# A change to a kernel

A Trainium2 kernel in Tile for eight cores. Each change is traced through the code before it is run; then its result is given, and at the end why.

## The inputs

From the reference program:

~~~python
kernel_name = 'mk_vit_tower_cls_d1_tok_img768_r4_6aee12'
~~~

The reference program's inputs, by name, type and shape, before any split over the cores:

~~~text
x: bfloat16 [64, 3, 224, 224]
cls_tok: bfloat16 [1, 1, 192]
L0_tok_ln1_g: bfloat16 [768]
L0_tok_ln1_b: bfloat16 [768]
L0_tok_W_proj: bfloat16 [768, 192]
L0_tok_b_proj: bfloat16 [192]
L0_tok_ln2_g: bfloat16 [192]
L0_tok_ln2_b: bfloat16 [192]
L0_tok_pos_embedding: bfloat16 [1, 197, 192]
L0_tok_cls_token: bfloat16 [1, 1, 192]
L0_attn_qkv_w: bfloat16 [2304, 192]
L0_attn_proj_w: bfloat16 [192, 768]
L0_attn_proj_b: bfloat16 [192]
L0_attn_tab_kv: bfloat16 [30, 64]
L0_attn_tab_kh: bfloat16 [30, 64]
L0_attn_tab_vv: bfloat16 [30, 64]
L0_attn_tab_vh: bfloat16 [30, 64]
L0_ffn_w_fc_sh: bfloat16 [192, 192]
L0_ffn_w_proj_sh: bfloat16 [192, 192]
L0_ffn_w1: bfloat16 [8, 192, 192]
L0_ffn_w2: bfloat16 [8, 192, 192]
L0_ffn_router_w: bfloat16 [8, 192]
L0_ffn_balance_bias: bfloat16 [8]
~~~

## The kernel

This version passes the check below.

~~~python
import numpy as np
import ml_dtypes
import concourse.bass as bass
import concourse.tile as tile
from concourse import mybir
BF = mybir.dt.bfloat16
FH = mybir.dt.float16
F32 = mybir.dt.float32
I32 = mybir.dt.int32
U32 = mybir.dt.uint32
ALU = mybir.AluOpType
ACT = mybir.ActivationFunctionType
AX = mybir.AxisListType
EPS = 1e-5
NI = 8
N = 198
T = NI * N
D = 192
H = 12
QT = 99
SCALE = 0.125
def input_shard_spec():
    return {"x": (("core_a", "core_b", "hbm"), None, None, None)}
def _consts():
    ident = np.eye(128, dtype=np.float32)
    t = np.arange(N)
    r = t - 1
    oh = np.zeros((29, N), np.float32)
    for a in range(15):
        oh[a] = (r // 14 == a) & (t >= 1)
    for a in range(14):
        oh[15 + a] = (r % 14 == a) & (t >= 1)
    ohv = np.concatenate([oh, np.ones((1, N), np.float32)], 0)
    return ident, oh, ohv.T.copy()
def kernel(tc, ins, outs):
    nc = tc.nc
    out = outs[0]
    bf = ml_dtypes.bfloat16
    ident_np, oh_np, ohv_np = _consts()
    ident_d = nc.inline_tensor(ident_np.astype(bf), name="c_ident")
    oh_d = nc.inline_tensor(np.concatenate([np.tile(oh_np, (1, 24)), np.zeros((35, 24 * N), np.float32)]).astype(bf), name="c_oh")
    zero_d = nc.inline_tensor(np.zeros((35, 9504), bf), name="c_zero")
    ohv_d = nc.inline_tensor(np.ascontiguousarray(np.broadcast_to(
        ohv_np.reshape(2, QT, 1, 30).transpose(1, 0, 2, 3), (QT, 2, H, 30))).reshape(QT, -1).astype(bf), name="c_ohv")
    iota_d = nc.inline_tensor(np.arange(8, dtype=np.float32).reshape(1, 8), name="c_iota")
    A = lambda name: ins[name][:]
    x = ins["x"][:]
    with tc.sbuf_pool(name="persist", bufs=1) as pp, \
            tc.tile_pool(name="dram", bufs=1, space=bass.MemoryType.DRAM) as dp, \
            tc.psum_pool(name="ps", bufs=1) as psp:
        def bank(shape, dt=F32):
            return psp.tile(shape, dt, tag="m", bufs=4, name="m")
        def bank2():
            return psp.tile([128, 2, 512], F32, tag="s", bufs=2, name="s")
        ident = pp.tile([128, 128], BF, name="ident")
        identh = pp.tile([128, 128], FH, name="identh")
        xT = pp.tile([128, 2, T], FH, name="xT")
        bigA = pp.tile([128, 10752], BF, name="bigA")
        bigB = pp.tile([112, 11520], BF, name="bigB")
        bigC = pp.tile([128, 6336], BF, name="bigC")
        OT = bigA[:, 0:6 * T].rearrange("p (t n) -> p t n", t=6)
        OTb = bigC[0:90].rearrange("p (t n) -> p t n", t=4)
        UT = pp.tile([128, 2, 2, 2, 180], BF, name="UT")
        Zt = bigB[0:90].rearrange("p (a g s d) -> p a g s d", a=2, g=2, s=15)
        pT = pp.tile([128, 6, D], BF, name="pT")
        w1s = pp.tile([96, 2, 8 * D], BF, name="w1s")
        wsh = pp.tile([96, 2, 256], BF, name="wsh")
        w2s = pp.tile([128, 12, D], BF, name="w2s")
        w2sh = pp.tile([128, 2, D], BF, name="w2sh")
        rwT = pp.tile([96, 2, 8], BF, name="rwT")
        idc = pp.tile([97, 2, 96], BF, name="idc")
        bb8 = pp.tile([QT, 8], BF, name="bb8")
        iota = pp.tile([QT, 8], F32, name="iota")
        ones = pp.tile([128, 128], BF, name="ones")
        nc.vector.memset(ones[:], 1.0)
        rl_all = pp.tile([QT, 16, 12], F32, name="rl_all")
        epst = pp.tile([128, 1], F32, name="epst")
        nc.vector.memset(epst[:], EPS)
        nc.scalar.preload_act_table_set("natural_log_exp_and_others")
        def rstd(dst, mv):
            np_ = dst.shape[0]
            nc.scalar.activation(dst, mv, ACT.Ln, bias=epst[0:np_])
            nc.scalar.activation(dst, dst, ACT.Exp, scale=-0.5)
        Bd = [dp.tile([15, H, T], BF, name=f"Bd{i}") for i in range(2)]
        Zd = [dp.tile([H, 30, D], BF, name=f"Zd{i}") for i in range(2)]
        h0D = dp.tile([NI, N, D], F32, name="h0D")
        cD = dp.tile([4, 8, 396], BF, name="cD")
        pb_pool = tc.sbuf_pool(name="pb", bufs=1)
        pbp = pb_pool.__enter__()
        wT = pbp.tile([128, 2, 2304], BF, name="wT")
        QQ = pbp.tile([128, 2 * H * 396], BF, name="QQ")
        Qs = [QQ[:, i * H * 396:(i + 1) * H * 396].rearrange("p (h n) -> p h n", h=H) for i in range(2)]
        Ks = [pbp.tile([128, H, 396], BF, name=f"K{i}") for i in range(2)]
        VV = pbp.tile([128, 3 * 2 * H * 94], BF, name="VV")
        Pt = [pbp.tile([128, 2, 396], BF, name=f"P{i}") for i in range(4)]
        Vs = [VV[:, i * 2 * H * 94:(i + 1) * 2 * H * 94].rearrange("p (t h d) -> p t h d", t=2, h=H) for i in range(3)]
        with tc.sbuf_pool(name="pa", bufs=1) as pa:
            img = bigA[0:112].rearrange("p (c f) -> p c f", c=3)
            W = bigC[:, 3456:4608].rearrange("p (a c d) -> p a c d", a=2, c=3)
            g1 = pa.tile([128, 2, 3], BF, name="g1")
            b1 = pa.tile([128, 2, 3], BF, name="b1")
            bp = pa.tile([1, D], BF, name="bp")
            def load_img(c):
                nc.sync.dma_start(out=img[:, c], in_=x[:, c].rearrange("b (h p) w -> b h (p w)", h=14))
            load_img(0)
            nc.scalar.dma_start(out=ident[:], in_=ident_d[:])
            nc.sync.dma_start(out=W, in_=A("L0_tok_W_proj").rearrange("(a f c) d -> f a c d", a=2, c=3))
            nc.scalar.dma_start(out=g1[:], in_=A("L0_tok_ln1_g").rearrange("(a f c) -> f a c", a=2, c=3))
            nc.scalar.dma_start(out=b1[:], in_=A("L0_tok_ln1_b").rearrange("(a f c) -> f a c", a=2, c=3))
            nc.gpsimd.dma_start(out=bp[:], in_=A("L0_tok_b_proj").unsqueeze(0))
            load_img(1)
            load_img(2)
            b2 = pa.tile([112, D], BF, name="b2")
            nc.gpsimd.dma_start(out=b2[:], in_=A("L0_tok_ln2_b").partition_broadcast(112))
            g2 = pa.tile([112, D], BF, name="g2")
            nc.gpsimd.dma_start(out=g2[:], in_=A("L0_tok_ln2_g").partition_broadcast(112))
            pos = A("L0_tok_pos_embedding")
            cls = pa.tile([2, D], BF, name="cls")
            nc.gpsimd.dma_start(out=cls[0:1], in_=A("cls_tok")[0])
            nc.gpsimd.dma_start(out=cls[1:2], in_=A("L0_tok_cls_token")[0])
            cadd = pa.tile([2, D], BF, name="cadd")
            nc.vector.memset(cadd[:], 0.0)
            nc.gpsimd.dma_start(out=cadd[1:2], in_=pos[0, 0:1, :])
            tabs = pa.tile([60, 2, 64], BF, name="tabs")
            tabv = pa.tile([60, 2, 64], BF, name="tabv")
            for dst, kv, kh in ((tabs, "L0_attn_tab_kv", "L0_attn_tab_kh"), (tabv, "L0_attn_tab_vv", "L0_attn_tab_vh")):
                nc.gpsimd.dma_start(out=dst[0:30, 0], in_=A(kv))
                nc.gpsimd.dma_start(out=dst[30:60, 0], in_=A(kh))
            t0 = pa.tile([96, 2, 64], BF, name="t0")
            nc.gpsimd.dma_start(out=t0[:, 0], in_=A("L0_attn_tab_vv")[0].partition_broadcast(96))
            nc.gpsimd.dma_start(out=t0[:, 1], in_=A("L0_attn_tab_vh")[0].partition_broadcast(96))
            pb = pa.tile([96, 2], BF, name="pb")
            nc.gpsimd.dma_start(out=pb[:], in_=A("L0_attn_proj_b").rearrange("(k p) -> p k", p=96))
            rwn = pa.tile([8, D], BF, name="rwn")
            nc.gpsimd.dma_start(out=rwn[:], in_=A("L0_ffn_router_w")[:, :])
            nc.gpsimd.dma_start(out=bb8[:], in_=A("L0_ffn_balance_bias").partition_broadcast(QT))
            nc.gpsimd.dma_start(out=iota[:], in_=iota_d[0].partition_broadcast(QT))
            posb = pa.tile([112, 14, D], BF, name="posb")
            nc.sync.dma_start(
                out=posb[:], in_=pos[0, 1:197, :].rearrange("(h w) d -> h (w d)", h=14).unsqueeze(0).to_broadcast([NI, 14, 14 * D]))
            qkvn = bigC[:, 0:3456].rearrange("p (t c) -> p t c", t=18)
            qv = A("L0_attn_qkv_w").rearrange("(t p) c -> p t c", p=128)
            for q in range(3):
                nc.sync.dma_start(out=qkvn[:, q * 6:q * 6 + 6], in_=qv[:, q * 6:q * 6 + 6])
            pwn = bigC[0:96, 4608:6144].rearrange("p (k e) -> p k e", k=2)
            nc.sync.dma_start(out=pwn, in_=A("L0_attn_proj_w").rearrange("(k p) e -> p k e", p=96))
            ohv = pa.tile([QT, 2, H, 30], BF, name="ohv")
            nc.sync.dma_start(out=ohv[:].rearrange("p t h a -> p (t h a)"), in_=ohv_d[:, :])
            nc.sync.dma_start(out=xT[96:128].bitcast(BF).rearrange("p k n -> p (k n)"), in_=zero_d[0:32, 0:2 * T])
            nc.sync.dma_start(out=wT[96:128].rearrange("p k n -> p (k n)"), in_=zero_d[0:32, 0:4608])
            for i in range(2):
                nc.sync.dma_start(out=Ks[i][64:128].rearrange("p h n -> p (h n)"), in_=oh_d[:, :])
            nc.vector.memset(wsh[:], 0.0)
            nc.vector.memset(w2sh[64:128, 1], 0.0)
            nc.vector.memset(UT[96:128], 0.0)
            for k in range(2):
                nc.sync.dma_start(out=w1s[:, k].rearrange("p (e h) -> p e h", e=8),
                                  in_=A("L0_ffn_w1").rearrange("e (k p) h -> k p e h", p=96)[k])
            nc.sync.dma_start(out=wsh[:, :, 0:D], in_=A("L0_ffn_w_fc_sh").rearrange("(k p) h -> p k h", p=96))
            nc.sync.dma_start(out=w2s[:], in_=A("L0_ffn_w2").rearrange("e h c -> (e h) c").rearrange("(m p) c -> p m c", p=128))
            nc.sync.dma_start(out=w2sh[:, 0], in_=A("L0_ffn_w_proj_sh")[0:128, :])
            nc.sync.dma_start(out=w2sh[0:64, 1], in_=A("L0_ffn_w_proj_sh")[128:192, :])
            jj = [(a, c) for c in range(3) for a in range(2)]
            Wg = pa.tile([128, 6, D], F32, name="Wg")
            Wgb = pa.tile([128, 6, D], FH, name="Wgb")
            Wc = pa.tile([128, 6, D + 1], FH, name="Wc")
            onesh = pa.tile([128, 128], FH, name="onesh")
            nc.vector.tensor_copy(onesh[:], ones[:])
            nc.gpsimd.memset(Wc[:, :, D:D + 1], 1.0)
            imv = img.rearrange("p c (y w q) -> p c w y q", y=16, q=16)
            imr = bigB[:, 0:10752].rearrange("p (w c f) -> p w c f", w=14, c=3)
            nc.vector.tensor_copy(imr[:, :, 0].rearrange("p w (y q) -> p w y q", q=16), imv[:, 0])
            nc.vector.tensor_copy(identh[:], ident[:])
            nc.vector.tensor_copy(imr[:, :, 1].rearrange("p w (y q) -> p w y q", q=16), imv[:, 1])
            nc.vector.tensor_copy(imr[:, :, 2].rearrange("p w (y q) -> p w y q", q=16), imv[:, 2])
            for j, (a, c) in enumerate(jj):
                nc.vector.tensor_scalar(Wg[:, j], W[:, a, c], g1[:, a, c:c + 1], None, ALU.mult)
            nc.scalar.copy(Wgb[:], Wg[:])
            bW = pa.tile([112, D], F32, name="bW")
            def fold():
                ps = bank([128, 512])
                for j in range(6):
                    nc.tensor.matmul(ps[:, 0:D], onesh[:], Wgb[:, j], start=j == 0, stop=j == 5)
                for j, (a, c) in enumerate(jj):
                    nc.tensor.matmul(ps[0:112, D:2 * D], b1[:, a, c:c + 1].to_broadcast([128, 112]), W[:, a, c], start=j == 0, stop=False)
                nc.tensor.matmul(ps[0:112, D:2 * D], ones[0:1, 0:112], bp[:], start=False, stop=True)
                nc.vector.tensor_copy(bW[:], ps[0:112, D:2 * D])
                for j in range(6):
                    nc.vector.scalar_tensor_tensor(Wc[:, j, 0:D], ps[:, 0:D], -1.0 / 768, Wg[:, j], ALU.mult, ALU.add)
            imf = imr.rearrange("p w c f -> p w (c f)")
            st1 = pa.tile([112, 14, 2, 6], F32, name="st1")
            mv1 = pa.tile([112, 14, 2], F32, name="mv1")
            Y = VV[0:112, 0:5376].bitcast(F32).rearrange("p (w d) -> p w d", w=14)
            st2 = pa.tile([112, 14, 6], F32, name="st2")
            mv2 = pa.tile([112, 14, 2], F32, name="mv2")
            st3 = pa.tile([112, 14, 6], F32, name="st3")
            mv3 = pa.tile([112, 14, 2], F32, name="mv3")
            rs1 = pa.tile([112, 14], F32, name="rs1")
            rs2 = pa.tile([112, 14], F32, name="rs2")
            rs3 = pa.tile([112, 14], F32, name="rs3")
            nm = pa.tile([112, 14], F32, name="nm")
            sq = pa.tile([112, 14], F32, name="sq")
            sx = pa.tile([112, 14], F32, name="sx")
            junk = pa.tile([112, 768], BF, name="junk")
            posf = QQ[0:112, 0:5376].bitcast(F32).rearrange("p (w d) -> p w d", w=14)
            xl = QQ[0:112, 5376:8064].bitcast(FH).rearrange("p (w d) -> p w d", w=14)
            nc.gpsimd.tensor_tensor(posf, posb[:], b2[:].unsqueeze(1).to_broadcast([112, 14, D]), ALU.add)
            for i in range(4):
                nc.gpsimd.memset(Pt[i][96:128], 0.0)
            xf_ = xT[:].rearrange("p k (i t) -> p k i t", i=NI)
            xv_ = xT[0:96].rearrange("p k (i t) -> p k i t", i=NI)
            groups = ((0, 4), (4, 8), (8, 12), (12, 14))
            pyvs = {}
            last = {}
            def after(f):
                with tc.issue_after(last["v"].ins), tc.issue_after(last["p"].ins):
                    f()
            def s1(g):
                w0, w1_ = groups[g]
                nw = w1_ - w0
                na = (1, 1, 3, 2)[g]
                py = bank2()
                pyv = pyvs[g] = py[0:112].rearrange("p a (b f) -> p (a b) f", b=2)
                xws = []
                def tr(w):
                    pt = bank([128, 6, 112], BF)
                    for j, (a, c) in enumerate(jj):
                        nc.tensor.transpose(pt[:, j], imr[:, w, c, a * 128:(a + 1) * 128], ident[0:112, 0:112])
                    xw = pa.tile([128, 6, 112], BF, name="xw", bufs=4)
                    nc.scalar.copy(xw[:], pt[:])
                    xws.append(xw)
                def mm(w):
                    for j in range(6):
                        last["p"] = nc.tensor.matmul(pyv[:, w - w0, 0:D + 1], xws[w - w0][:, j], Wc[:, j], start=j == 0, stop=j == 5)
                    if w - w0 >= na:
                        for a in range(2):
                            nc.vector.bn_stats(st1[:, w, a], imf[:, w, a * 384:(a + 1) * 384])
                        nc.vector.bn_aggr(mv1[:, w], st1[:, w].rearrange("p a s -> p (a s)"))
                    else:
                        nc.scalar.activation(junk[:], imf[:, w], ACT.Square, accum_out=sq[:, w:w + 1])
                tr(w0)
                tr(w0 + 1)
                if g == 0:
                    tr(w0 + 2)
                    tr(w0 + 3)
                    fold()
                for w in range(w0, w1_):
                    if g and w + 2 < w1_:
                        tr(w + 2)
                    mm(w)
                wa = slice(w0, w0 + na)
                nc.vector.tensor_scalar(sx[:, wa], pyv[:, 0:na, D], 1.0 / 768, None, ALU.mult)
                nc.vector.tensor_tensor(sx[:, wa], sx[:, wa], sx[:, wa], ALU.mult)
                last["v"] = nc.vector.scalar_tensor_tensor(mv1[:, wa, 1], sq[:, wa], 1.0 / 768, sx[:, wa], ALU.mult, ALU.subtract)
                rstd(rs1[:, w0:w1_], mv1[:, w0:w1_, 1])
            def s2(g):
                w0, w1_ = groups[g]
                ws = slice(w0, w1_)
                for w in range(w0, w1_):
                    nc.vector.scalar_tensor_tensor(Y[:, w], pyvs[g][:, w - w0, 0:D], rs1[:, w:w + 1], bW[:], ALU.mult, ALU.add)
                    nc.vector.bn_stats(st2[:, w], Y[:, w])
                    nc.vector.bn_aggr(mv2[:, w], st2[:, w])
                rstd(rs2[:, ws], mv2[:, ws, 1])
                if g < 2:
                    last["v"] = nc.vector.scalar_tensor_tensor(nm[:, ws], mv2[:, ws, 0], -1.0, rs2[:, ws], ALU.mult, ALU.mult)
                    for w in range(w0, w1_):
                        nc.scalar.activation(Y[:, w], Y[:, w], ACT.Identity, scale=rs2[:, w:w + 1], bias=nm[:, w:w + 1])
                    nc.gpsimd.tensor_tensor(Y[:, ws], Y[:, ws], g2[:].unsqueeze(1).to_broadcast([112, w1_ - w0, D]), ALU.mult)
                    nc.gpsimd.tensor_tensor(Y[:, ws], Y[:, ws], posf[:, ws], ALU.add)
                else:
                    for w in range(w0, w1_):
                        nc.vector.scalar_tensor_tensor(Y[:, w], Y[:, w], mv2[:, w, 0:1], g2[:], ALU.subtract, ALU.mult)
                        last["v"] = nc.vector.scalar_tensor_tensor(Y[:, w], Y[:, w], rs2[:, w:w + 1], posf[:, w], ALU.mult, ALU.add)
            def s3(g):
                w0, w1_ = groups[g]
                nw = w1_ - w0
                ws = slice(w0, w1_)
                for w in range(w0, w1_):
                    nc.vector.bn_stats(st3[:, w], Y[:, w])
                    nc.vector.bn_aggr(mv3[:, w], st3[:, w])
                rstd(rs3[:, ws], mv3[:, ws, 1])
                last["v"] = nc.vector.scalar_tensor_tensor(nm[:, ws], mv3[:, ws, 0], -1.0, rs3[:, ws], ALU.mult, ALU.mult)
                for w in range(w0, w1_):
                    nc.scalar.activation(xl[:, w], Y[:, w], ACT.Identity, scale=rs3[:, w:w + 1], bias=nm[:, w:w + 1])
            def s4(g):
                w0, w1_ = groups[g]
                nw = w1_ - w0
                ws = slice(w0, w1_)
                for k in range(2):
                    pt = bank([128, 4, 112], FH)
                    for w in range(w0, w1_):
                        nc.tensor.transpose(pt[0:96, w - w0], xl[:, w, k * 96:(k + 1) * 96], identh[0:112, 0:112])
                    for b in range(2):
                        o = xv_[:, k, b * 4:b * 4 + 4, 2:198].rearrange("p i (h w) -> p i h w", w=14)[:, :, :, ws]
                        s_ = pt[0:96, 0:nw].rearrange("p w (i h) -> p i h w", i=NI)[:, b * 4:b * 4 + 4]
                        nc.scalar.copy(o, s_)
            def prep_cls():
                cf = pa.tile([2, D], F32, name="cf")
                cb = pa.tile([2, D], FH, name="cb")
                cs = pa.tile([2, 6], F32, name="cs")
                cm = pa.tile([2, 2], F32, name="cm")
                cr = pa.tile([2, 1], F32, name="cr")
                nc.vector.tensor_tensor(cf[:], cls[:], cadd[:], ALU.add)
                nc.sync.dma_start(out=h0D[:, 0:2].rearrange("i t d -> t i d"), in_=cf[:].unsqueeze(1).to_broadcast([2, NI, D]))
                nc.vector.bn_stats(cs[:], cf[:])
                nc.vector.bn_aggr(cm[:], cs[:])
                rstd(cr[:], cm[:, 1:2])
                nc.vector.tensor_scalar(cb[:], cf[:], cm[:, 0:1], cr[:], ALU.subtract, ALU.mult)
                return cb
            def prep_cls2(cb):
                pc = bank([128, 2, 2], FH)
                for k in range(2):
                    nc.tensor.transpose(pc[0:96, k], cb[:, k * 96:(k + 1) * 96], identh[0:2, 0:2])
                for k in range(2):
                    nc.vector.tensor_copy(xv_[:, k, :, 0:2], pc[0:96, k].unsqueeze(1).to_broadcast([96, NI, 2]))
            def prep_w(k, q):
                def f():
                    pt = bank([128, 6, 128], BF)
                    for t in range(6):
                        nc.tensor.transpose(pt[0:96, t], qkvn[:, q * 6 + t, k * 96:(k + 1) * 96], ident[:])
                    (nc.vector.tensor_copy if k else nc.scalar.copy)(wT[0:96, k, q * 768:(q + 1) * 768], pt[0:96].rearrange("p t f -> p (t f)"))
                return f
            tabT = []
            def prep_tab():
                for s, tb in enumerate((tabs, tabv)):
                    nc.vector.tensor_copy(tb[:, 1], tb[:, 0])
                    pt = bank([128, 64], BF)
                    nc.tensor.transpose(pt[:, 0:60], tb[:].rearrange("p a b -> p (a b)"), ident[0:60, 0:60])
                    bd = pa.tile([128, 2, 60], BF, name=f"bd{s}")
                    nc.gpsimd.memset(bd[:], 0.0)
                    tz = pa.tile([128, 2], F32, name=f"tz{s}")
                    nc.vector.tensor_copy(tz[:], pt[:, 0:60].rearrange("p (a r) -> p a r", a=2)[:, :, 0])
                    for hh in range(2):
                        pr = slice(hh * 64, hh * 64 + 64)
                        for a in range(2):
                            nc.vector.tensor_scalar(bd[pr, hh, a * 30:(a + 1) * 30], pt[pr, a * 30:(a + 1) * 30],
                                                    tz[pr, a:a + 1], None, ALU.subtract)
                    tabT.append(bd)
            def prep_u(k, g):
                def f():
                    pu = bank([128, 3, 2, 60])
                    for t in range(3):
                        nc.tensor.matmul(pu[0:96, t].rearrange("p a r -> p (a r)"), qkvn[:, g * 3 + t, k * 96:(k + 1) * 96],
                                         tabT[0][:].rearrange("p a r -> p (a r)"), start=True, stop=True)
                    for a in range(2):
                        (nc.scalar.copy if a else nc.vector.tensor_copy)(
                            UT[0:96, k, a, g].rearrange("p (r h) -> p h r", h=6),
                            pu[0:96].rearrange("p t e r -> p (t e) r")[:, :, a * 30:(a + 1) * 30])
                return f
            def prep_p():
                for t2 in range(2):
                    pt = bank([128, 3, 2, 96], BF)
                    for t in range(3):
                        for k in range(2):
                            nc.tensor.transpose(pt[:, t, k], pwn[:, k, (t2 * 3 + t) * 128:(t2 * 3 + t + 1) * 128], ident[0:96, 0:96])
                    nc.vector.tensor_copy(pT[:, t2 * 3:t2 * 3 + 3], pt[:].rearrange("p t k c -> p t (k c)"))
            zs = pa.tile([120, 6, D], BF, name="zs")
            def prep_z():
                for t2 in range(3):
                    pz = bank([128, 2, D])
                    for e in range(2):
                        nc.tensor.matmul(pz[0:120, e], tabT[1][:].rearrange("p a r -> p (a r)"), pT[:, t2 * 2 + e], start=True, stop=True)
                    (nc.scalar.copy if t2 % 2 else nc.vector.tensor_copy)(zs[:, t2 * 2:t2 * 2 + 2], pz[0:120])
                for hh in range(2):
                    for a in range(2):
                        nc.sync.dma_start(
                            out=Zd[a][:].rearrange("(t e) r c -> r e t c", e=2)[:, hh],
                            in_=zs[hh * 60 + a * 30: hh * 60 + a * 30 + 30])
            def prep_r():
                pr8 = bank([128, 2, 8], BF)
                for k in range(2):
                    nc.tensor.transpose(pr8[0:96, k], rwn[:, k * 96:(k + 1) * 96], ident[0:8, 0:8])
                nc.vector.tensor_copy(rwT[:], pr8[0:96])
            def prep_c():
                ps_ = pa.tile([96, 2, 64], F32, name="ps_")
                for k in range(2):
                    nc.vector.tensor_reduce(ps_[:, k], pwn[:, k].rearrange("p (h d) -> p d h", d=64), axis=AX.X, op=ALU.add)
                tsum = pa.tile([96, 64], F32, name="tsum")
                nc.vector.tensor_tensor(tsum[:], t0[:, 0], t0[:, 1], ALU.add)
                nc.vector.tensor_tensor(ps_[:], ps_[:], tsum[:].unsqueeze(1).to_broadcast([96, 2, 64]), ALU.mult)
                cst = pa.tile([96, 2], F32, name="cst")
                csb = pa.tile([96, 2, 97], BF, name="csb")
                nc.vector.tensor_reduce(cst[:], ps_[:], axis=AX.X, op=ALU.add)
                nc.vector.tensor_tensor(cst[:], cst[:], pb[:], ALU.add)
                nc.vector.tensor_copy(csb[:, :, 0:96], ident[0:96, 0:96].unsqueeze(1).to_broadcast([96, 2, 96]))
                nc.vector.tensor_copy(csb[:, :, 96], cst[:])
                pt = bank([128, 2, 96], BF)
                for k in range(2):
                    nc.tensor.transpose(pt[0:97, k], csb[:, k], ident[0:96, 0:96])
                nc.vector.tensor_copy(idc[:], pt[0:97])
            Bs = pa.tile([90, 2, 2, T], BF, name="Bs")
            nc.gpsimd.memset(Bs[:].rearrange("p a g (i t) -> p (a g) i t", i=NI)[:, :, :, 0:1], 0.0)
            def uw(a, g, k, c0):
                return UT[:, k, a, g, (15 - c0) * 6:(15 - c0) * 6 + (15 - a) * 6]
            def bias(a, g, c0s, ev):
                na = (15 - a) * 6
                bv = Bs[:, a, g].rearrange("p (i t) -> p i t", i=NI)
                pq = bank([128, 4, NI, 14])
                nq = len(c0s)
                for gi, c0 in enumerate(c0s):
                    for k in range(2):
                        if a == 0:
                            rhs = xf_[:, k, :, 1 + c0 * 14:15 + c0 * 14]
                        else:
                            rhs = xf_[:, k, :, 1:197].rearrange("p i (j c) -> p i j c", c=14)[:, :, :, c0]
                        nc.tensor.matmul(pq[0:na, gi], uw(a, g, k, c0), rhs, start=k == 0, stop=k == 1)
                if a == 0:
                    dst = bv[0:na, :, 1 + c0s[0] * 14:1 + c0s[0] * 14 + nq * 14].rearrange("p i (c j) -> p i c j", j=14)
                    src = pq[0:na, 0:nq].rearrange("p c i j -> p i c j")
                else:
                    step = c0s[1] - c0s[0]
                    dst = bv[0:na, :, 1:197].rearrange("p i (j c) -> p i j c", c=14)[:, :, :, c0s[0]:c0s[-1] + 1:step]
                    src = pq[0:na, 0:nq].rearrange("p c i j -> p i j c")
                ev(dst, src)
            def bias_last(a, g):
                na = (15 - a) * 6
                bv = Bs[:, a, g].rearrange("p (i t) -> p i t", i=NI)
                pq = bank([128, NI])
                c0 = 14 if a == 0 else 0
                for k in range(2):
                    nc.tensor.matmul(pq[0:na], uw(a, g, k, c0), xf_[:, k, :, 197], start=k == 0, stop=k == 1)
                nc.vector.tensor_copy(bv[0:na, :, 197], pq[0:na])
                nc.sync.dma_start(out=Bd[a][0:15 - a, g * 6:(g + 1) * 6], in_=Bs[0:na, a, g])
            def bias1(q):
                c0s = ((1, 2, 3, 4), (5, 6, 7, 8), (9, 10, 11, 12), (0, 13))[q]
                for g in range(2):
                    bias(1, g, c0s, (nc.vector.tensor_copy, nc.scalar.copy)[g])
            s1(0)
            s1(1)
            after(prep_tab)
            after(prep_w(0, 0))
            after(prep_w(1, 0))
            s2(0)
            s1(2)
            after(prep_u(0, 0))
            after(prep_u(1, 0))
            s2(1)
            with tc.issue_after(last["v"].ins):
                s3(0)
            with tc.issue_after(last["v"].ins):
                cb = prep_cls()
            after(prep_w(0, 1))
            after(prep_w(1, 1))
            s1(3)
            after(prep_u(0, 1))
            after(prep_u(1, 1))
            s4(0)
            s2(2)
            with tc.issue_after(last["v"].ins):
                s3(1)
            after(prep_w(0, 2))
            after(prep_w(1, 2))
            s2(3)
            s4(1)
            bias1(0)
            s3(2)
            after(prep_p)
            after(lambda: prep_cls2(cb))
            s4(2)
            bias1(1)
            s3(3)
            after(prep_z)
            after(prep_r)
            s4(3)
            nc.sync.dma_start(out=h0D[:, 2:198].rearrange("i (h w) d -> i h (w d)", w=14), in_=Y.rearrange("p w d -> p (w d)"))
            nc.sync.dma_start(out=QQ[93:128], in_=zero_d[:, :])
            nc.sync.dma_start(out=VV[99:128], in_=zero_d[0:29, 0:6768])
            for i in range(3):
                nc.gpsimd.tensor_copy(Vs[i][0:QT, :, :, 64:94], ohv[:])
            for g in range(2):
                for q in range(4):
                    bias(0, g, tuple(range(q * 4, min(q * 4 + 4, 14))), (nc.vector.tensor_copy, nc.scalar.copy)[q % 2])
                bias_last(0, g)
            bias1(2)
            bias1(3)
            bias_last(1, 0)
            bias_last(1, 1)
            after(prep_c)
        pz_pool = tc.sbuf_pool(name="pz", bufs=1, side="right")
        pz = pz_pool.__enter__()
        bT = [pz.tile([97, 2, T], BF, name=f"bT{a}") for a in range(2)]
        cnt = pz.tile([QT, 4], F32, name="cnt")
        cntb = pz.tile([QT, 1], BF, name="cntb")
        good = pz.tile([QT, 2, 192], F32, name="good")
        okf = pz.tile([1, 1], I32, name="okf")
        nc.gpsimd.memset(bT[0][96:97], 1.0)
        for a in range(2):
            nc.gpsimd.memset(bT[a][0:96].rearrange("p k (i t) -> p k i t", i=NI)[:, :, :, 0:1], 0.0)
        def bias_rows(pr):
            cols = slice(pr * 396, (pr + 1) * 396)
            nc.sync.dma_start(out=Qs[pr % 2][64:79], in_=Bd[0][:, :, cols])
            nc.sync.dma_start(out=Qs[pr % 2][79:93], in_=Bd[1][0:14, :, cols])
        def qk(pr, j):
            cols = slice(pr * 396, (pr + 1) * 396)
            m = (j // 2) + 6 * (j % 2)
            pm = bank([128, 512])
            for k in range(2):
                nc.tensor.matmul(pm[:, 0:396], wT[:, k, m * 128:(m + 1) * 128], xT[:, k, cols], start=k == 0, stop=k == 1)
            dst = (Qs if m < 6 else Ks)[pr % 2]
            jh = (m % 6) * 2
            nc.vector.tensor_copy(dst[0:64, jh], pm[0:64, 0:396])
            nc.scalar.copy(dst[0:64, jh + 1], pm[64:128, 0:396])
        def val(im, i):
            kt, vh = divmod(i, 2)
            t0_ = im * N + kt * QT
            pv = bank([128, 6, 64])
            for k in range(2):
                nc.tensor.matmul(pv[0:QT].rearrange("p h d -> p (h d)"), xT[:, k, t0_:t0_ + QT],
                                 wT[:, k, 1536 + vh * 384:1536 + (vh + 1) * 384], start=k == 0, stop=k == 1)
            (nc.vector.tensor_copy if vh else nc.scalar.copy)(Vs[im % 3][0:QT, kt, vh * 6:(vh + 1) * 6, 0:64], pv[0:QT])
        Ps = {}
        Oms = [pbp.tile([QT, 2, 768], BF, name=f"Om{i}") for i in range(2)]
        Obs = [pbp.tile([QT, 2, 2, 30, 6], BF, name=f"Ob{i}") for i in range(2)]
        def scores(n):
            im, hp = divmod(n, 6)
            pr, e = divmod(im, 2)
            Q, K = Qs[pr % 2], Ks[pr % 2]
            S = bank2()
            for s in range(2):
                for kt in range(2):
                    nc.tensor.matmul(S[0:QT, s, kt * N:(kt + 1) * N],
                                     K[:, hp * 2 + s, e * N + kt * QT:e * N + (kt + 1) * QT],
                                     Q[:, hp * 2 + s, e * N:(e + 1) * N], start=True, stop=True)
            P = Ps[n] = Pt[n % 4]
            nc.scalar.activation(P[0:QT], S[0:QT, :, 0:396], ACT.Exp, scale=SCALE)
        def values(n):
            im, hp = divmod(n, 6)
            V, P = Vs[im % 3], Ps[n]
            Om, Ob = Oms[im % 2], Obs[im % 2]
            po = bank([128, 2, 2, 94])
            for qt in range(2):
                for s in range(2):
                    for kt in range(2):
                        nc.tensor.matmul(po[0:QT, qt, s], P[:, s, kt * N + qt * QT:kt * N + (qt + 1) * QT],
                                         V[:, kt, hp * 2 + s, :], start=kt == 0, stop=kt == 1)
            rl = rl_all[:, im * 2:im * 2 + 2, hp * 2:hp * 2 + 2]
            nc.vector.reciprocal(rl, po[0:QT, :, :, 93])
            nc.vector.tensor_tensor(
                Om[:, :, hp * 128:(hp + 1) * 128].rearrange("p q (h d) -> p q h d", d=64), po[0:QT, :, :, 0:64],
                rl.unsqueeze(3).to_broadcast([QT, 2, 2, 64]), ALU.mult)
            g, h6 = divmod(hp * 2, 6)
            nc.vector.tensor_tensor(
                Ob[:, :, g, :, h6:h6 + 2].rearrange("p q a h -> p q h a"), po[0:QT, :, :, 64:94],
                rl.unsqueeze(3).to_broadcast([QT, 2, 2, 30]), ALU.mult)
        def flip(im, qt):
            Om, Ob = Oms[im % 2], Obs[im % 2]
            tok = slice(im * N + qt * QT, im * N + (qt + 1) * QT)
            pt = bank([128, 10, 100], BF)
            for t in range(6):
                nc.tensor.transpose(pt[:, t, 0:QT], Om[:, qt, t * 128:(t + 1) * 128], ident[0:QT, 0:QT])
            for a in range(2):
                for g in range(2):
                    nc.tensor.transpose(pt[0:90, 6 + a * 2 + g, 0:QT],
                                        Ob[:, qt, g, a * 15:a * 15 + 15].rearrange("p a h -> p (a h)"), ident[0:QT, 0:QT])
            (nc.vector.tensor_copy if qt else nc.scalar.copy)(OT[:, :, tok], pt[:, 0:6, 0:QT])
            (nc.scalar.copy if qt else nc.vector.tensor_copy)(OTb[:, :, tok], pt[0:90, 6:10, 0:QT])
        bias_rows(0)
        with tc.manual_schedule(engines={mybir.EngineType.PE}):
            for a in range(2):
                for g in range(2):
                    na = 15 - a
                    zd = Zd[a][:]
                    src = bass.AP(zd.tensor, zd.offset + (g * 6 * 30 + 1 + a) * D, [[D, na], [30 * D, 6], [1, na * D]])
                    zt = nc.sync.dma_start(out=Zt[0:na * 6, a, g, 0:na].rearrange("p s c -> p (s c)"), in_=src)
                    tc.keep_in_program_order(zt)
            for j in range(12):
                qk(0, j)
            for i in range(4):
                val(0, i)
            scores(0)
            for n in range(48):
                im, hp = divmod(n, 6)
                if n % 12 == 0 and n < 36:
                    bias_rows(n // 12 + 1)
                if n < 47:
                    scores(n + 1)
                if n < 36:
                    qk(n // 12 + 1, n % 12)
                if im < 7 and hp < 4:
                    val(im + 1, hp)
                if im and hp in (1, 2):
                    flip(im - 1, hp - 1)
                values(n)
            flip(7, 0)
            flip(7, 1)
        def value_bias():
            for a in range(2):
                na = (15 - a) * 6
                bv = bT[a][0:96].rearrange("p k (i t) -> p k i t", i=NI)
                for mh in range(2):
                    mc = slice(mh * 96, (mh + 1) * 96)
                    def zw(c0, g):
                        return Zt[0:na, a, g, 14 - a - c0, mc]
                    def ot(g):
                        return OTb[0:na, a * 2 + g].rearrange("p (i t) -> p i t", i=NI)
                    for q in range(4):
                        nq = 4 if q < 3 else 2
                        pq = bank([128, 4, NI, 14])
                        for gi in range(nq):
                            c0 = q * 4 + gi
                            for g in range(2):
                                if a == 0:
                                    rhs = ot(g)[:, :, 1 + c0 * 14:15 + c0 * 14]
                                else:
                                    rhs = ot(g)[:, :, 1:197].rearrange("p i (j c) -> p i j c", c=14)[:, :, :, c0]
                                nc.tensor.matmul(pq[0:96, gi], zw(c0, g), rhs, start=g == 0, stop=g == 1)
                        if a == 0:
                            dst = bv[:, mh, :, 1 + q * 56:1 + q * 56 + nq * 14].rearrange("p i (c j) -> p i c j", j=14)
                            src = pq[0:96, 0:nq].rearrange("p c i j -> p i c j")
                        else:
                            dst = bv[:, mh, :, 1:197].rearrange("p i (j c) -> p i j c", c=14)[:, :, :, q * 4:q * 4 + nq]
                            src = pq[0:96, 0:nq].rearrange("p c i j -> p i j c")
                        (nc.vector.tensor_copy if q % 2 else nc.scalar.copy)(dst, src)
                    c0 = 14 if a == 0 else 0
                    pq = bank([128, NI])
                    for g in range(2):
                        nc.tensor.matmul(pq[0:96], zw(c0, g), ot(g)[:, :, 197], start=g == 0, stop=g == 1)
                    nc.vector.tensor_copy(bv[:, mh, :, 197], pq[0:96])
        rlv = rl_all[:].rearrange("p t h -> p (t h)")
        nc.vector.tensor_scalar(good[:, 0], rlv, 1e-30, None, ALU.is_ge)
        nc.vector.scalar_tensor_tensor(good[:, 1], rlv, 1e30, good[:, 0], ALU.is_le, ALU.mult)
        nc.vector.tensor_reduce(cnt[:, 0:1], good[:, 1], axis=AX.X, op=ALU.add)
        nc.vector.tensor_copy(cntb[:], cnt[:, 0:1])
        pk = bank([128, 8])
        nc.tensor.matmul(pk[0:1, 0:1], cntb[:], ones[0:QT, 0:1], start=True, stop=True)
        nc.vector.tensor_copy(okf[:], pk[0:1, 0:1])
        value_bias()
        okv = nc.values_load(okf[0:1, 0:1], min_val=0, max_val=QT * 192)
        with tc.If(okv < QT * 192):
            P2 = pz.tile([QT, 2, 2, N], BF, name="P2")
            mx = pz.tile([QT, 2, 2], F32, name="mx")
            def scores_max(n):
                im, hp = divmod(n, 6)
                pr, e = divmod(im, 2)
                Q, K = Qs[pr % 2], Ks[pr % 2]
                S = bank2()
                for s in range(2):
                    for qt in range(2):
                        nc.tensor.matmul(S[0:QT, s, qt * N:(qt + 1) * N],
                                         Q[:, hp * 2 + s, e * N + qt * QT:e * N + (qt + 1) * QT],
                                         K[:, hp * 2 + s, e * N:(e + 1) * N], start=True, stop=True)
                    nc.vector.tensor_reduce(mx[:, s], S[0:QT, s, 0:2 * N].rearrange("p (q k) -> p q k", q=2), axis=AX.X, op=ALU.max)
                nc.vector.tensor_scalar(mx[:], mx[:], -SCALE, None, ALU.mult)
                P = Ps[n] = Pt[n % 4]
                pt = bank([128, 2, 2, 2, 100], BF)
                for s in range(2):
                    for qt in range(2):
                        nc.scalar.activation(P2[:, s, qt], S[0:QT, s, qt * N:(qt + 1) * N], ACT.Exp,
                                             bias=mx[:, s, qt:qt + 1], scale=SCALE)
                        for kt in range(2):
                            nc.tensor.transpose(pt[0:QT, s, kt, qt, 0:QT], P2[:, s, qt, kt * QT:(kt + 1) * QT], ident[0:QT, 0:QT])
                    nc.vector.tensor_copy(P[0:QT, s].rearrange("p (k q n) -> p k q n", k=2, q=2), pt[0:QT, s, :, :, 0:QT])
            for pr in range(4):
                bias_rows(pr)
                for j in range(12):
                    qk(pr, j)
                for im in (2 * pr, 2 * pr + 1):
                    for i in range(4):
                        val(im, i)
                    for hp in range(6):
                        scores_max(im * 6 + hp)
                        values(im * 6 + hp)
                    flip(im, 0)
                    flip(im, 1)
            value_bias()
        pb_pool.__exit__(None, None, None)
        with tc.sbuf_pool(name="pc", bufs=1) as pc_:
            mine = [pc_.tile([QT, 2, D], BF, name=f"mine{c}") for c in range(8)]
            every = [pc_.tile([QT, 8, 2, D], BF, name=f"every{c}") for c in range(8)]
            h1 = pc_.tile([QT, 16, D], F32, name="h1")
            nc.sync.dma_start(out=h1[:].rearrange("p (i e) d -> p i (e d)", e=2), in_=h0D[:].rearrange("i (p e) d -> p i (e d)", e=2))
            fr = {}
            def proj(ch):
                st = pc_.tile([QT, 4, 6], F32, name="st", bufs=2)
                mv = pc_.tile([QT, 4, 2], F32, name="mv", bufs=2)
                rs = pc_.tile([QT, 4], F32, name="rs", bufs=2)
                nmr = pc_.tile([QT, 4], F32, name="nmr", bufs=2)
                x2 = pc_.tile([QT, 4, D], FH, name="x2", bufs=2)
                for t2 in range(2):
                    po = bank([128, 2, D])
                    b0 = (ch * 2 + t2) * N
                    for e in range(2):
                        gs = slice(b0 + e, b0 + N, 2)
                        for t in range(6):
                            nc.tensor.matmul(po[0:QT, e], OT[:, t, gs], pT[:, t], start=t == 0, stop=False)
                        for a in range(2):
                            for k in range(2):
                                kk = 96 if a else 97
                                nc.tensor.matmul(po[0:QT, e, k * 96:(k + 1) * 96], bT[a][0:kk, k, gs], idc[0:kk, k],
                                                 start=False, stop=a + k == 2)
                    hv = h1[:, ch * 4 + t2 * 2:ch * 4 + t2 * 2 + 2]
                    nc.vector.tensor_tensor(hv, po[0:QT], hv, ALU.add)
                    for e in range(2):
                        tt = t2 * 2 + e
                        nc.vector.bn_stats(st[:, tt], h1[:, ch * 4 + tt])
                        nc.vector.bn_aggr(mv[:, tt], st[:, tt])
                rstd(rs[:], mv[:, :, 1])
                nc.vector.scalar_tensor_tensor(nmr[:], mv[:, :, 0], -1.0, rs[:], ALU.mult, ALU.mult)
                for tt in range(4):
                    nc.scalar.activation(x2[:, tt], h1[:, ch * 4 + tt], ACT.Identity, scale=rs[:, tt:tt + 1], bias=nmr[:, tt:tt + 1])
                fr[ch] = [x2]
            def route(ch):
                x2 = fr[ch][0]
                x2T = pc_.tile([96, 2, 4, QT], FH, name="x2T", bufs=2)
                pt = bank([128, 2, 4, 100], FH)
                for tt in range(4):
                    for k in range(2):
                        nc.tensor.transpose(pt[0:96, k, tt, 0:QT], x2[:, tt, k * 96:(k + 1) * 96], identh[0:QT, 0:QT])
                nc.vector.tensor_copy(x2T[:], pt[0:96, :, :, 0:QT])
                pr_ = bank([128, 4, 8])
                for tt in range(4):
                    for k in range(2):
                        nc.tensor.matmul(pr_[0:QT, tt], x2T[:, k, tt], rwT[:, k], start=k == 0, stop=k == 1)
                sg = pc_.tile([QT, 4, 8], F32, name="sg", bufs=2)
                nc.scalar.activation(sg[:], pr_[0:QT], ACT.Exp, scale=-1.0)
                nc.vector.tensor_scalar(sg[:], sg[:], 1.0, None, ALU.add)
                nc.vector.reciprocal(sg[:], sg[:])
                sb = pc_.tile([QT, 4, 8], F32, name="sb", bufs=2)
                nc.vector.tensor_tensor(sb[:], sg[:], bb8[:].unsqueeze(1).to_broadcast([QT, 4, 8]), ALU.add)
                m8 = pc_.tile([QT, 4, 8], F32, name="m8", bufs=2)
                ix = pc_.tile([QT, 4, 8], U32, name="ix", bufs=2)
                for tt in range(4):
                    nc.vector.max(m8[:, tt], sb[:, tt])
                for tt in range(4):
                    nc.vector.max_index(ix[:, tt], m8[:, tt], sb[:, tt])
                xf = pc_.tile([QT, 4, 2], F32, name="xf", bufs=2)
                nc.vector.tensor_copy(xf[:], ix[:, :, 0:2])
                mk = pc_.tile([QT, 2, 4, 8], F32, name="mk", bufs=2)
                for s in range(2):
                    nc.vector.tensor_tensor(mk[:, s], iota[:].unsqueeze(1).to_broadcast([QT, 4, 8]),
                                            xf[:, :, s].unsqueeze(2).to_broadcast([QT, 4, 8]), ALU.is_equal)
                nc.vector.tensor_tensor(mk[:, 0], mk[:, 0], mk[:, 1], ALU.add)
                nc.vector.tensor_tensor(mk[:, 0], mk[:, 0], sg[:], ALU.mult)
                sm = pc_.tile([QT, 4], F32, name="sm", bufs=2)
                nc.vector.tensor_reduce(sm[:], mk[:, 0], axis=AX.X, op=ALU.add)
                nc.vector.tensor_scalar(sm[:], sm[:], 1e-20, None, ALU.add)
                nc.vector.reciprocal(sm[:], sm[:])
                cw = pc_.tile([QT, 4, 8], BF, name="cw", bufs=2)
                nc.vector.tensor_tensor(cw[:], mk[:, 0], sm[:].unsqueeze(2).to_broadcast([QT, 4, 8]), ALU.mult)
                fr[ch] = [x2T[:].rearrange("p k t n -> p k (t n)"), cw]
            def spread(ch):
                cw = fr[ch][1]
                pt = bank([128, 4, 100], BF)
                for tt in range(4):
                    nc.tensor.transpose(pt[0:8, tt, 0:QT], cw[:, tt], ident[0:QT, 0:QT])
                cT = pc_.tile([8, 4, QT], BF, name="cT", bufs=2)
                nc.vector.tensor_copy(cT[:], pt[0:8, :, 0:QT])
                nc.sync.dma_start(out=cD[ch], in_=cT[:].rearrange("p t n -> p (t n)"))
                cbc = pc_.tile([128, 4, 3, 396], BF, name="cbc", bufs=2)
                cv = cD[ch].rearrange("(m e) n -> e m n", e=2)
                nc.sync.dma_start(out=cbc[:, :, 0], in_=cv[0].partition_broadcast(128))
                nc.sync.dma_start(out=cbc[0:64, :, 1], in_=cv[0].partition_broadcast(64))
                nc.sync.dma_start(out=cbc[64:128, :, 1], in_=cv[1].partition_broadcast(64))
                nc.sync.dma_start(out=cbc[:, :, 2], in_=cv[1].partition_broadcast(128))
                fr[ch][1] = cbc[:].rearrange("p m r n -> p (m r) n")
            def fc1(ch, hs, mp):
                x2v = fr[ch][0]
                pf = bank2()
                for s in range(2):
                    m = mp * 2 + s
                    for k in range(2):
                        lw = w1s[:, k, m * 128:(m + 1) * 128] if m < 12 else wsh[:, k, (m - 12) * 128:(m - 11) * 128]
                        nc.tensor.matmul(pf[:, s, 0:396], lw, x2v[:, k], start=k == 0, stop=k == 1)
                hr = pc_.tile([128, 2, 396], BF, name="hr", bufs=3)
                nc.scalar.activation(hr[:], pf[:, :, 0:396], ACT.Relu)
                hv = hs[:, mp * 2:mp * 2 + 2]
                if mp in (6, 1, 4):
                    nc.scalar.activation(hv, hr[:], ACT.Square)
                else:
                    nc.vector.tensor_tensor(hv, hr[:], hr[:], ALU.mult)
            def gate(ch, hs, mp):
                hv = hs[:, mp * 2:mp * 2 + 2]
                (nc.gpsimd if mp in (0, 2) else nc.vector).tensor_tensor(hv, hv, fr[ch][1][:, mp * 2:mp * 2 + 2], ALU.mult)
            def fc2(ch, hs):
                for t2 in range(2):
                    po = bank([128, 2, D])
                    for e in range(2):
                        tt = t2 * 2 + e
                        ts_ = slice(tt * QT, (tt + 1) * QT)
                        for m_, m in enumerate((12, 13) + tuple(range(12))):
                            rw = w2s[:, m] if m < 12 else w2sh[:, m - 12]
                            nc.tensor.matmul(po[0:QT, e], hs[:, m, ts_], rw, start=m_ == 0, stop=m_ == 13)
                    im = ch * 2 + t2
                    nc.vector.tensor_tensor(mine[im][:], po[0:QT], h1[:, im * 2:im * 2 + 2], ALU.add)
            ov = out[:, :, :].rearrange("(r i) (p e) d -> i p r (e d)", r=8, e=2)
            with tc.collective(replica_groups=[list(range(8))], shared_outs=[e[:] for e in every], sems=8) as cc:
                def send(im):
                    cc.remote_dma_broadcast_einops(every[im][:], mine[im][:], remote_sem=cc.sems[im], repeat="R p t d -> S p R t d")
                def store(im):
                    cc.wait_inc(cc.sems[im], 16, acquire=[every[im][:]])
                    nc.sync.dma_start(out=ov[im], in_=every[im][:].rearrange("p r t d -> p r (t d)"))
                with tc.manual_schedule(engines={mybir.EngineType.PE, mybir.EngineType.SP}):
                    proj(0)
                    proj(1)
                    route(0)
                    for ch in range(4):
                        hs = pc_.tile([128, 14, 396], BF, name="hs", bufs=1)
                        for i, mp in enumerate((6, 0, 1, 2, 3, 4, 5)):
                            fc1(ch, hs, mp)
                            if i == 2 and ch == 0:
                                spread(0)
                            if i == 3 and ch < 3:
                                route(ch + 1)
                        for mp in range(6):
                            gate(ch, hs, mp)
                        if ch < 2:
                            proj(ch + 2)
                        if ch < 3:
                            spread(ch + 1)
                        fc2(ch, hs)
                        send(ch * 2)
                        send(ch * 2 + 1)
                        if ch == 2:
                            for im in range(4):
                                store(im)
                    for im in range(4, 8):
                        store(im)
        pz_pool.__exit__(None, None, None)
~~~

## The check

Each version is built for the chip and then run in the instruction-level simulator with its race detector on. The run must end, and the outputs must be finite and agree with the reference within bounds. A version can fail by a data race, a semaphore race, a deadlock, NaN or inf, wrong values, a read of memory that it has not written, or a refusal by the build. The simulator fills memory that was never written with NaN and refuses most reads of bytes that still belong to an earlier tile. Tile gives a tile its slot at its first write; tiles of one tag take their slots in the order in which the code first writes them, while other ready work may be reordered; a deadlock over slots is found when the kernel is built. The race detector takes semaphore waits and drains, with what follows from them, as order. Queue order serves between TensorE's matmuls and transposes, except in the row-tile case below; on another engine it does not order a compute instruction's write after an earlier compute instruction's read, whatever the distance. It also counts as data races, when nothing orders them, two engines on one PSUM bank and 32-partition quadrant, reads included; two matmuls from different row tiles of one tiling mode into one bank and quadrant; and two Pool instructions in which different Q7 cores both read or both write the same 16 partitions, the cores being counted from each operand's start partition. A wait on an engine's compute instruction covers its earlier compute instructions. Most reads of SBUF or PSUM bytes last written under another tensor's name are refused, padding included.

## Change 1, to the kernel above

~~~diff
--- before.py
+++ after.py
@@ -479,9 +479,12 @@
         pz_pool = tc.sbuf_pool(name="pz", bufs=1, side="right")
         pz = pz_pool.__enter__()
         bT = [pz.tile([97, 2, T], BF, name=f"bT{a}") for a in range(2)]
+        h1 = pz.tile([QT, 16, D], F32, name="h1")
+        h1_load = nc.sync.dma_start(out=h1[:].rearrange("p (i e) d -> p i (e d)", e=2), in_=h0D[:].rearrange("i (p e) d -> p i (e d)", e=2))
+        tc.keep_in_program_order(h1_load)
         cnt = pz.tile([QT, 4], F32, name="cnt")
         cntb = pz.tile([QT, 1], BF, name="cntb")
-        good = pz.tile([QT, 2, 192], F32, name="good")
+        good = pbp.tile([QT, 2, 192], F32, name="good")
         okf = pz.tile([1, 1], I32, name="okf")
         nc.gpsimd.memset(bT[0][96:97], 1.0)
         for a in range(2):
@@ -627,8 +630,8 @@
         value_bias()
         okv = nc.values_load(okf[0:1, 0:1], min_val=0, max_val=QT * 192)
         with tc.If(okv < QT * 192):
-            P2 = pz.tile([QT, 2, 2, N], BF, name="P2")
-            mx = pz.tile([QT, 2, 2], F32, name="mx")
+            P2 = pbp.tile([QT, 2, 2, N], BF, name="Pmax")
+            mx = pbp.tile([QT, 2, 2], F32, name="mx")
             def scores_max(n):
                 im, hp = divmod(n, 6)
                 pr, e = divmod(im, 2)
@@ -667,15 +670,13 @@
         with tc.sbuf_pool(name="pc", bufs=1) as pc_:
             mine = [pc_.tile([QT, 2, D], BF, name=f"mine{c}") for c in range(8)]
             every = [pc_.tile([QT, 8, 2, D], BF, name=f"every{c}") for c in range(8)]
-            h1 = pc_.tile([QT, 16, D], F32, name="h1")
-            nc.sync.dma_start(out=h1[:].rearrange("p (i e) d -> p i (e d)", e=2), in_=h0D[:].rearrange("i (p e) d -> p i (e d)", e=2))
             fr = {}
             def proj(ch):
                 st = pc_.tile([QT, 4, 6], F32, name="st", bufs=2)
                 mv = pc_.tile([QT, 4, 2], F32, name="mv", bufs=2)
                 rs = pc_.tile([QT, 4], F32, name="rs", bufs=2)
                 nmr = pc_.tile([QT, 4], F32, name="nmr", bufs=2)
-                x2 = pc_.tile([QT, 4, D], FH, name="x2", bufs=2)
+                x2 = pc_.tile([QT, 4, D], FH, name="x2", bufs=3)
                 for t2 in range(2):
                     po = bank([128, 2, D])
                     b0 = (ch * 2 + t2) * N
@@ -770,9 +771,9 @@
                     nc.vector.tensor_tensor(hv, hr[:], hr[:], ALU.mult)
             def gate(ch, hs, mp):
                 hv = hs[:, mp * 2:mp * 2 + 2]
-                (nc.gpsimd if mp in (0, 2) else nc.vector).tensor_tensor(hv, hv, fr[ch][1][:, mp * 2:mp * 2 + 2], ALU.mult)
-            def fc2(ch, hs):
-                for t2 in range(2):
+                (nc.gpsimd if mp in (0, 1, 2) else nc.vector).tensor_tensor(hv, hv, fr[ch][1][:, mp * 2:mp * 2 + 2], ALU.mult)
+            def fc2(ch, hs, t2):
+                if True:
                     po = bank([128, 2, D])
                     for e in range(2):
                         tt = t2 * 2 + e
@@ -793,26 +794,26 @@
                     proj(0)
                     proj(1)
                     route(0)
+                    proj(2)
+                    spread(0)
+                    proj(3)
                     for ch in range(4):
                         hs = pc_.tile([128, 14, 396], BF, name="hs", bufs=1)
                         for i, mp in enumerate((6, 0, 1, 2, 3, 4, 5)):
                             fc1(ch, hs, mp)
-                            if i == 2 and ch == 0:
-                                spread(0)
                             if i == 3 and ch < 3:
                                 route(ch + 1)
                         for mp in range(6):
                             gate(ch, hs, mp)
-                        if ch < 2:
-                            proj(ch + 2)
+                        fc2(ch, hs, 0)
                         if ch < 3:
                             spread(ch + 1)
-                        fc2(ch, hs)
+                        if ch:
+                            store(ch * 2 - 2)
+                            store(ch * 2 - 1)
+                        fc2(ch, hs, 1)
                         send(ch * 2)
                         send(ch * 2 + 1)
-                        if ch == 2:
-                            for im in range(4):
-                                store(im)
-                    for im in range(4, 8):
-                        store(im)
+                    store(6)
+                    store(7)
         pz_pool.__exit__(None, None, None)
~~~

### Trace

1. The diff, hunk by hunk.
- `h1` ([99,16,192] F32) moves from `pc_` to `pz`. Its load from `h0D` is issued right after `bT`, marked `keep_in_program_order`.
- `good` moves from `pz` to `pbp`.
- `P2` and `mx` move from `pz` to `pbp`; `P2` is renamed "Pmax".
- Tag `x2` goes from 2 to 3 slots.
- `gate` sends mp 1 to gpsimd as well as 0 and 2.
- `fc2` takes `t2`, and its loop becomes `if True:`.
- The main order changes. proj(2), spread(0) and proj(3) go before the loop, spread(ch+1) goes between the two fc2 halves, and stores follow one chunk behind.

2. Space while pb and pa are open. Rounded to 32 bytes, the persist pool holds 83,328 B: ident, identh and ones 768, xT 6336, bigA 21504, bigB 23040, bigC 12672, UT 2880, pT 2304, w1s 6144, wsh 1024, w2s 4608, w2sh 768, rl_all 768, idc 384, and 128 for rwT, bb8, iota and epst.
pb was wT 9216 + QQ 19008 + K 19008 + VV 13536 + P 6336 + Om 6144 + Ob 2880 = 76,128 B. With good 1536, Pmax 1584 and mx 32 it is 79,280 B.
pa sums to about 47,328 B: Bs 12672, xw 5376, posb 5376, Wg 4608, Wgb 2304, Wc 2336, zs 2304, junk 1536, ohv 1440, and the small tiles.
If pb reserves its full size from the start, the total is 209,936 B against about 208 KiB. It fits with about 2,900 B left.

3. Space with pb and pz open. pz is now bT 12672 + h1 12288 + 96 = 25,056 B. 83,328 + 79,280 + 25,056 = 187,664 B, which fits.

4. Space with pc and pz open. pc without h1 is mine 6144, every 49152, x2 4608, x2T 3168, cT 1600, cbc 19008, hr 4752, hs 11088, and about 2,500 of small tiles, near 102,020 B. With persist and pz the total is about 210,404 B.
Before the change pz also held good, P2 and mx (3,152 B), `h1` sat in pc at the same size, and x2 was one slot (1,536 B) smaller. The sum falls by 3152 − 1536 = 1,616 B from a layout that built. Space closes.

5. Names. pbp already holds tiles named P0..P3 through `name=f"P{i}"`. Would P2 collide in that pool? The rename to "Pmax" avoids sharing the tag "P2" with `Pt[2]`. "good" and "mx" are new to pbp, and "h1" is new to pz.

6. Lifetimes of the moved tiles. `good` is last read by the `tensor_reduce` into cnt. `P2` and `mx` are last used inside the If. `pb_pool.__exit__` comes after the If, so pc tiles laid over them are ordered by their releases.

7. The early load of `h1`. Who writes `h0D`? `prep_cls` writes rows 0:2 and the `Y` DMA writes 2:198. Both are traced before the load and cover all 198 rows. `h0D` is a pool tile, so the read after the writes is tracked. That matters because the Trainium skill (DMA page) says two DMAs through one queue are not ordered without the completion semaphore; the tracked wait supplies it.
h1's bytes at the right end may lie over pa tiles such as `Bs`. Those belong to a closed pool, and the first write of h1 waits for their release. Their readers, the Bd stores and prep_c, come earlier in the program and need nothing from h1.

8. Can `keep_in_program_order(h1_load)` make a cycle on SP? Ahead of it are the h0D, Bd and Zd stores, and behind it are `bias_rows(0)` and the Zt loads. It waits only on things ahead of it, and no pa instruction waits for a later DMA, so there is no cycle. The earlier use pins an SP DMA inside a block that fixes only PE; this one stands outside any such block. The printed code does not show how the call treats that, so it remains as residual risk.

9. Does anything disturb h1 between load and proj? Its writers are `hv = po + hv` in proj, on rows ch*4..ch*4+3, and its readers are bn_stats, the activation and fc2. proj(3) touches rows 12..15, while fc2(0) reads rows 0..3. The rows are disjoint. The If block's `scores_max`, `values`, `flip` and `value_bias` never name h1.

10. `x2` slots. proj(0) takes slot 0, proj(1) slot 1, then route(0) reads x2(0). proj(2) takes slot 2. proj(3) takes slot 0, whose last reader is route(0)'s transposes, earlier on PE. Live afterwards are 1, 2 and 3, read by route(1), route(2) and route(3). With two slots proj(2) would survive but proj(3) would need x2(1), which route(1) has not yet read, and the build would deadlock; three slots close it. `st`, `mv`, `rs` and `nmr` are consumed inside proj, so two suffice.

11. The `fr` entries. route(0) sets `[x2T, cw]` and spread(0) replaces index 1 with cbc before the loop, so gate(0) gets cbc. route(ch+1) at i == 3 precedes spread(ch+1). x2T(ch+1) uses the slot of ch−1, whose last fc1 is past. cbc(ch+1) uses that of ch−1, whose gates are past; for ch = 0 it is a fresh slot. cw and cT alternate the same way.

12. The gates. mp 1 on Pool has `hv`, `hv` and cbc, all bf16 in SBUF, starting at partition 0 over 128 partitions. There is no PSUM operand, so Pool is legal. Core k handles partitions 16k..16k+15 in each of the three gates, so no partitions are crossed between cores. Writers of hv (ACT Square for mp 1) and PE's fc2 are on other engines, and these dependencies are tracked through the tile.

13. fc2 and PSUM. fc2(ch,0) runs m = 12, 13, 0..11 for each e, with `start` at m_ = 0 and `stop` at 13. The e = 1 start clears bits in the bank after e = 0 has finished, and nothing accumulates into e = 0 afterwards, so this is harmless. Then come spread's `pt` and fc2(ch,1)'s `po`, each its own "m" tile. Four slots turn over because each is evacuated by a DVE or ACT instruction that needs no later PE work. `hs` has one slot, freed by fc2(ch,1), which stands before fc1(ch+1) on PE. Both `t2` values are called, so all eight `mine` tiles are written.

14. Stores. The loop gives ch 1: stores 0, 1; ch 2: 2, 3; ch 3: 4, 5; and finally 6, 7. Each sem is waited on once to 16, as before, and each is private to one `im`. At ch = 1 the wait for sems[0] follows send(0), which stood at the end of ch 0. Could two cores wait on each other? In the code every core's send(2ch−2) and send(2ch−1) come before that wait, and these sends need fc2(ch−1) and nothing behind that wait, so no cycle arises, whichever queue sends. spread(ch+1)'s DMAs precede the waits, so the next chunk is not starved. `acquire=[every[im][:]]` orders the store's read after arrival, and no `every[im]` is written twice.

15. Weighing. No fault was found. The riskiest new access is the early DMA into `h1` at the right end, over former pa bytes and from DRAM rows just written. It is closed by `h0D` being a tracked tile and by its place after the `pa` block. What remains is the unseen behaviour of `keep_in_program_order` outside a manual schedule. The forecast is a pass.

Verdict before the run: it passes the check (chance of passing: 85 in 100).

### Result

The version passed the check.

## Why change 1 passed

A near version deadlocked:

~~~text
concourse.bass_interp.DeadlockException: Deadlock detected!
Tile s_2845 (needed by I-2846, InstMatmult from kernel.py::642) is waiting for a slot of tag 's' (without tag= or offset=, a tile's tag is its name) of pool 'ps' (bufs=2); all of that tag's slots are held by s_2775, s_2810.
Tile P2_2695 (needed by I-2784, InstActivation from kernel.py::651) is waiting for a slot of tag 'P2' (without tag= or offset=, a tile's tag is its name) of pool 'pb' (bufs=1); all of that tag's slots are held by P2_140.
If the tiles on a line above must be live at the same time, raise bufs= for their tag or give some of them another tag.
[cut]
~~~

From that version to this one:

~~~diff
--- before.py
+++ after.py
@@ -631,5 +631,5 @@
         okv = nc.values_load(okf[0:1, 0:1], min_val=0, max_val=QT * 192)
         with tc.If(okv < QT * 192):
-            P2 = pbp.tile([QT, 2, 2, N], BF, name="P2")
+            P2 = pbp.tile([QT, 2, 2, N], BF, name="Pmax")
             mx = pbp.tile([QT, 2, 2], F32, name="mx")
             def scores_max(n):
~~~

The easiest place to break was moving the fallback's tiles into `pbp`. That pool already holds `Pt = [pbp.tile([128, 2, 396], BF, name=f"P{i}") for i in range(4)]`. By the message a tile's tag is its name when no tag is given, so `name="P2"` would share one slot (bufs=1) with `Pt[2]`. The near version does this. Its message says `P2_2695`, needed by I-2784 (an InstActivation, likely the one that writes `P2[:, s, qt]`), waits for a slot held by `P2_140`, likely `Pt[2]`. `Pt[2]` cannot be released, because `scores_max` still writes it through `P = Ps[n] = Pt[n % 4]` and `values` reads it. The score banks `s_2775` and `s_2810` then stay held, likely behind the stalled activations. `name="Pmax"` gives the scratch tile its own tag. Before the change the name was harmless, since P2 lived in `pz`.

The rest holds too. `x2` has 3 slots for the early `proj(2)` and `proj(3)`. `h1` is loaded after both writers of `h0D`, a tracked tile. Each store's wait comes after this core's matching sends.

On a chip. No chip run of this version is shown, and a pass in the simulator leaves that open.

The trace in hindsight. Step 5 decided it: it saw the `P{i}` names in `pbp` and that "Pmax" avoids the shared tag, though it did not follow the collision to a deadlock. Several sums are off. Step 4 says small tiles "about 2,500" and a total "about 210,404 B"; with every tile rounded to 32 bytes the printed shapes give 2,176 B of small tiles, 101,792 B for `pc_` and 210,176 B in all, still under about 212,800 B. Steps 2 and 3 leave the `P{i}` tiles and Pmax at 1,584 B each where rounding gives 1,600 B, so pb is 79,360 B and the totals are 210,016 and 187,744 B, not 209,936 and 187,664 B; about 2,800 B are left in step 2. For the same reason the fall in step 4 is 1,632 B, not 1,616 B. Step 8 left open how `keep_in_program_order` acts outside a manual schedule, and steps 7 and 8 rested on unseen builder behaviour; the pass settles that for this build. Step 10's deadlock with two `x2` slots was not run and does not follow from the code: the manual schedule fixes only PE and SP, and no PE instruction ahead of route(1) needs x2(3), so proj(3)'s writes of `x2` could wait on ACT behind other ready work until route(1) has read x2(1).

To carry over. When a tile is moved to another Tile pool, compare its name with every name there, f-string names included: the same name means shared slots when no tag is given, and with bufs=1 a resident tile whose remaining uses depend on the new tile deadlocks the build.
